# A change to a kernel

A Trainium2 kernel in Tile. Each change is traced through the code before it is run; then its result is given, and at the end why.

## The inputs

The reference program's inputs, by name, type and shape:

~~~text
x: float32 [32, 64, 256]
ctx_2048: float32 [32, 64, 256]
L0_attn_Wq: float32 [256, 256]
L0_attn_bq: float32 [256]
L0_attn_Wk: float32 [256, 256]
L0_attn_bk: float32 [256]
L0_attn_Wv: float32 [256, 256]
L0_attn_bv: float32 [256]
L0_xattn_W_q: float32 [64, 64]
L0_xattn_W_k: float32 [64, 64]
L0_xattn_W_v: float32 [64, 64]
L0_xattn_W_o: float32 [64, 64]
L0_ffn_gate_kernel: float32 [256, 8]
L0_ffn_w0_kernel: float32 [8, 256, 512]
L0_ffn_w1_kernel: float32 [8, 256, 512]
L0_ffn_wo_kernel: float32 [8, 512, 256]
~~~

## The kernel

This version passes the check below.

~~~python
from contextlib import ExitStack
import concourse.bass as bass
import concourse.tile as tile
from concourse import mybir
from concourse.masks import make_identity
from concourse._compat import with_exitstack
F32 = mybir.dt.float32
AF = mybir.ActivationFunctionType
ALU = mybir.AluOpType
AX = mybir.AxisListType
PSUM = bass.MemoryType.PSUM
P = 128
C = 256
S = 64
HD = 16
NE = 8
MLP = 512
EPS = 1e-5
NEG = -1.0e9
MASK0, HM16, HM32, LOWER, NCONST = 0, 128, 136, 140, 204
@with_exitstack
def kernel_body(
    ctx: ExitStack,
    tc: tile.TileContext,
    x: bass.AP,
    cx: bass.AP,
    wqkv: bass.AP,
    bqk: bass.AP,
    bv: bass.AP,
    wx: bass.AP,
    gate: bass.AP,
    w0: bass.AP,
    w1: bass.AP,
    wo: bass.AP,
    consts: bass.AP,
    out: bass.AP,
):
    nc = tc.nc
    NT = x.shape[0]
    NTILE = NT // P
    LEAD = 4
    DONE = object()
    TPC = 2
    NCHUNK = NTILE // TPC
    CT = TPC * P
    NB = 4
    BT = NT // NB
    TPB = BT // P
    NX = C // 8
    keep = ctx.enter_context(tc.tile_pool(name="keep", bufs=1))
    wexp = ctx.enter_context(tc.tile_pool(name="wexp", bufs=2))
    ident = keep.tile([P, P], F32, tag="ident", name="ident")
    make_identity(nc, ident)
    mhalf = keep.tile([P, TPC], F32, tag="mhalf", name="mhalf")
    nc.gpsimd.memset(mhalf, -0.5)
    cst = keep.tile([P, NCONST], F32, tag="cst", name="cst")
    w_sb = keep.tile([P, 2, 3, C], F32, tag="w_sb", name="w_sb")
    bqk_sb = keep.tile([P, 2, 2], F32, tag="bqk_sb", name="bqk_sb")
    bq4 = keep.tile([P, 2], F32, tag="bq4", name="bq4")
    bv_sb = keep.tile([P, C], F32, tag="bv_sb", name="bv_sb")
    wx_sb = keep.tile([P, 4, P], F32, tag="wx_sb", name="wx_sb")
    gate_sb = keep.tile([P, 2, NE], F32, tag="gate_sb", name="gate_sb")
    xr = [
        keep.tile([P, C], F32, tag=f"xr{t}", name=f"xr{t}") for t in range(NTILE)
    ]
    xnT3 = [
        keep.tile([P, 2, BT], F32, tag=f"xnT3_{b}", name=f"xnT3_{b}") for b in range(NB)
    ]
    comb = [
        keep.tile([P, TPC, NE], F32, tag=f"comb{c}", name=f"comb{c}")
        for c in range(NCHUNK)
    ]
    x_v = x.rearrange("(c t p) d -> c p t d", p=P, t=TPC)
    cx_v = cx.rearrange("(c t p) d -> c p t d", p=P, t=TPC)
    out_v = out.rearrange("(t p) d -> t p d", p=P)
    def load_expert(e):
        w0e = wexp.tile([P, 2, MLP], F32, tag="w0e", name=f"w0e{e}")
        w1e = wexp.tile([P, 2, MLP], F32, tag="w1e", name=f"w1e{e}")
        woe = wexp.tile([P, MLP // P, C], F32, tag="woe", name=f"woe{e}")
        nc.sync.dma_start(w0e, w0[e].rearrange("(k p) m -> p k m", p=P))
        nc.sync.dma_start(w1e, w1[e].rearrange("(k p) m -> p k m", p=P))
        nc.sync.dma_start(woe, wo[e].rearrange("(k p) d -> p k d", p=P))
        return w0e, w1e, woe
    experts = {}
    with tc.tile_pool(name="io", bufs=6) as io, tc.tile_pool(
        name="pa", bufs=2
    ) as pa, tc.tile_pool(name="blk", bufs=1) as blk, tc.tile_pool(
        name="sm", bufs=4
    ) as sm, tc.tile_pool(name="ps_b", bufs=2, space=PSUM) as ps_b, tc.tile_pool(
        name="ps_s", bufs=4, space=PSUM
    ) as ps_s:
        NV = 5
        v1 = [
            blk.tile([P, 2, 8, 2, HD + 1], F32, tag=f"v1_{i}", name=f"v1_{i}")
            for i in range(NV)
        ]
        v2 = [
            blk.tile([P, 2, 4, 2, NX + 1], F32, tag=f"v2_{i}", name=f"v2_{i}")
            for i in range(NV)
        ]
        for v, n in [(v, HD) for v in v1] + [(v, NX) for v in v2]:
            nc.gpsimd.memset(v, 0.0)
            for a in range(2):
                rows = slice(S * a, S * a + S)
                for b in range(2):
                    nc.gpsimd.memset(v[rows, b, :, a, n : n + 1], 1.0)
        def load_chunk(c):
            x_sb = io.tile([P, TPC, C], F32, tag="x_sb", name=f"x_sb{c}")
            nc.sync.dma_start(x_sb, x_v[c])
            cx_sb = io.tile([P, TPC, C], F32, tag="cx_sb", name=f"cx_sb{c}")
            nc.sync.dma_start(cx_sb, cx_v[c])
            return x_sb, cx_sb
        nc.gpsimd.memset(wx_sb, 0.0)
        loaded, projected, logits = {0: load_chunk(0)}, {}, {}
        nc.sync.dma_start(w_sb, wqkv.rearrange("(k p) w o -> p k w o", p=P))
        nc.sync.dma_start(bqk_sb, bqk)
        nc.sync.dma_start(bv_sb, bv.to_broadcast([P, C]))
        nc.sync.dma_start(cst, consts)
        for b in range(2):
            rows = slice(S * b, S * b + S)
            nc.sync.dma_start(wx_sb[rows, :, rows], wx)
        nc.sync.dma_start(gate_sb, gate.rearrange("(k p) e -> p k e", p=P))
        nc.vector.tensor_scalar_mul(bq4, bqk_sb[:, 0, :], 0.25)
        mask = cst[:, MASK0:HM16].rearrange("p (o k) -> p o k", o=2)
        hm16 = cst[:, HM16:HM32]
        hm32 = cst[:, HM32:LOWER]
        lower = cst[:, LOWER:NCONST].rearrange("p (e f) -> p e f", e=NE)
        def layernorm(ins, outs, tag):
            n = len(ins)
            mv = sm.tile([P, n, 2], F32, tag=f"mv{n}", name=f"mv_{tag}")
            for i, t in enumerate(ins):
                st = sm.tile([P, 6], F32, tag="st", name=f"st_{tag}_{i}")
                nc.vector.bn_stats(st, t)
                nc.vector.bn_aggr(mv[:, i, :], st)
            ve = sm.tile([P, n], F32, tag=f"ve{n}", name=f"ve_{tag}")
            nc.vector.tensor_scalar_add(ve, mv[:, :, 1], EPS)
            rs = sm.tile([P, n], F32, tag=f"rs{n}", name=f"rs_{tag}")
            nc.gpsimd.tensor_tensor(rs, ve, mhalf[:, :n], ALU.pow)
            for i, (t, o) in enumerate(zip(ins, outs)):
                nc.vector.tensor_scalar(
                    o, t, mv[:, i, 0:1], rs[:, i : i + 1], ALU.subtract, ALU.mult
                )
        def transposed(src, dst, tag):
            pt = ps_s.tile([P, 512], F32, tag="s", name=f"ptr_{tag}")
            for k in range(2):
                nc.tensor.transpose(
                    pt[:, k * P : k * P + P], src[:, k * P : k * P + P], ident
                )
            nc.scalar.copy(dst, pt[:, : 2 * P].rearrange("p (k t) -> p k t", k=2))
        def project(c):
            if c not in loaded:
                loaded[c] = load_chunk(c)
            x_sb, _ = loaded[c]
            xn = pa.tile([P, TPC, C], F32, tag="xn", name=f"xn{c}")
            layernorm(
                [x_sb[:, t, :] for t in range(TPC)],
                [xn[:, t, :] for t in range(TPC)],
                f"a{c}",
            )
            yield
            xnT = pa.tile([P, 2, CT], F32, tag="xnT", name=f"xnT{c}", bufs=3)
            for t in range(TPC):
                transposed(xn[:, t, :], xnT[:, :, t * P : t * P + P], f"a{c}_{t}")
            yield
            qT = pa.tile([P, 2, CT], F32, tag="qT", name=f"qT{c}", bufs=3)
            kT = pa.tile([P, 2, CT], F32, tag="kT", name=f"kT{c}", bufs=3)
            projected[c] = xnT, qT, kT
            for w in range(2):
                pq = ps_s.tile([P, 2, CT], F32, tag="s", name=f"pq_{c}_{w}")
                for o in range(2):
                    for k in range(2):
                        nc.tensor.matmul(
                            pq[:, o, :],
                            w_sb[:, k, w, o * P : o * P + P],
                            xnT[:, k, :],
                            start=k == 0,
                            stop=k == 1,
                        )
                    if w == 0:
                        nc.scalar.activation(
                            qT[:, o, :],
                            pq[:, o, :],
                            AF.Identity,
                            bias=bq4[:, o : o + 1],
                            scale=0.25,
                        )
                    else:
                        nc.scalar.activation(
                            kT[:, o, :],
                            pq[:, o, :],
                            AF.Identity,
                            bias=bqk_sb[:, 1, o : o + 1],
                        )
        def self_attention(n):
            c, t = divmod(n, TPC)
            xnT, qT, kT = projected[c]
            cols = slice(t * P, t * P + P)
            v = v1[n % NV]
            pv = ps_s.tile([P, 2, P], F32, tag="s", name=f"pv{n}")
            for b in range(2):
                for a in range(2):
                    for k in range(2):
                        nc.tensor.matmul(
                            pv[S * a : S * a + S, b, :],
                            xnT[:, k, t * P + S * b : t * P + S * b + S],
                            w_sb[:, k, 2, a * P : a * P + P],
                            start=k == 0,
                            stop=k == 1,
                        )
            for a in range(2):
                rows = slice(S * a, S * a + S)
                nc.vector.tensor_tensor(
                    v[rows, :, :, a, 0:HD],
                    pv[rows].rearrange("p b (h d) -> p b h d", d=HD),
                    bv_sb[rows, a * P : a * P + P]
                    .rearrange("p (h d) -> p h d", d=HD)
                    .unsqueeze(1)
                    .to_broadcast([S, 2, 8, HD]),
                    ALU.add,
                )
            kb = pa.tile([P, 2, 2, 8, S], F32, tag="kb", name=f"kb{n}")
            for o in range(2):
                nc.gpsimd.tensor_tensor(
                    kb[:, o],
                    kT[:, o, cols]
                    .rearrange("p (b k) -> p b k", b=2)
                    .unsqueeze(2)
                    .to_broadcast([P, 2, 8, S]),
                    hm16.unsqueeze(1).unsqueeze(3).to_broadcast([P, 2, 8, S]),
                    ALU.mult,
                )
            yield
            psc = ps_b.tile([P, 2, 8, S], F32, tag="b", name=f"psc{n}")
            for o in range(2):
                for b in range(2):
                    nc.tensor.matmul(
                        psc[S * b : S * b + S, o, :, :],
                        qT[:, o, t * P + S * b : t * P + S * b + S],
                        kb[:, o, b],
                        start=True,
                        stop=True,
                    )
            pr = pa.tile([P, 16, S], F32, tag="pr", name=f"pr{n}")
            nc.vector.tensor_tensor(
                pr.rearrange("p (o h) k -> p o h k", o=2),
                psc,
                mask.unsqueeze(2).to_broadcast([P, 2, 8, S]),
                ALU.add,
            )
            mx = sm.tile([P, 16], F32, tag="mx", name=f"mx{n}")
            nc.vector.tensor_reduce(mx, pr, AX.X, ALU.max)
            nc.gpsimd.tensor_tensor(
                pr, pr, mx.unsqueeze(2).to_broadcast([P, 16, S]), ALU.subtract
            )
            nc.scalar.activation(pr, pr, AF.Exp)
            yield
            prf = pr.rearrange("p h k -> p (h k)")
            ppt = ps_b.tile([P, 8, P], F32, tag="b", name=f"ppt{n}")
            for h in range(8):
                nc.tensor.transpose(ppt[:, h, :], prf[:, h * P : h * P + P], ident)
            pt = pa.tile([P, 8, P], F32, tag="pt", name=f"pt{n}")
            nc.scalar.copy(pt, ppt)
            yield
            po = ps_s.tile([P, 8, 2, HD + 1], F32, tag="s", name=f"po{n}")
            for h in range(8):
                for b in range(2):
                    nc.tensor.matmul(
                        po[S * b : S * b + S, h],
                        pt[:, h, S * b : S * b + S],
                        v[:, b, h],
                        start=True,
                        stop=True,
                    )
            pof = po.rearrange("p h a d -> p (h a) d")
            rd = sm.tile([P, 16], F32, tag="rd", name=f"rd{n}")
            nc.vector.reciprocal(rd, pof[:, :, HD])
            at = pa.tile([P, 16, HD], F32, tag="at", name=f"at{n}")
            nc.vector.tensor_tensor(
                at,
                pof[:, :, 0:HD],
                rd.unsqueeze(2).to_broadcast([P, 16, HD]),
                ALU.mult,
            )
            nc.gpsimd.tensor_tensor(
                xr[n], loaded[c][0][:, t, :], at.rearrange("p h d -> p (h d)"), ALU.add
            )
        def cross_attention(n):
            c, t = divmod(n, TPC)
            ctxt = loaded[c][1][:, t, :]
            v = v2[n % NV]
            xn2 = pa.tile([P, C], F32, tag="xn2", name=f"xn2_{n}", bufs=6)
            layernorm([xr[n]], [xn2], f"b{n}")
            yield
            pqk = ps_s.tile([P, 2, 2, P], F32, tag="s", name=f"pqk{n}")
            for w, src in ((1, ctxt), (0, xn2)):
                for k in range(2):
                    nc.tensor.matmul(
                        pqk[:, w, k, :],
                        src[:, k * P : k * P + P],
                        wx_sb[:, w, :],
                        start=True,
                        stop=True,
                    )
            qT2 = pa.tile([P, 2, P], F32, tag="qT2", name=f"qT2_{n}")
            nc.scalar.copy(qT2, pqk[:, 0])
            kb2 = pa.tile([P, 2, 2, 4, S], F32, tag="kb2", name=f"kb2_{n}")
            nc.vector.tensor_tensor(
                kb2.rearrange("p k b h e -> p (k b) h e"),
                pqk[:, 1]
                .rearrange("p k (b e) -> p (k b) e", b=2)
                .unsqueeze(2)
                .to_broadcast([P, 4, 4, S]),
                hm32.unsqueeze(1).unsqueeze(3).to_broadcast([P, 4, 4, S]),
                ALU.mult,
            )
            pv2 = ps_s.tile([P, 2, 4, NX], F32, tag="s", name=f"pv2_{n}")
            ctx_h = ctxt.rearrange("p (h a d) -> p a h d", a=2, d=NX)
            for b in range(2):
                for a in range(2):
                    nc.tensor.matmul(
                        pv2[S * a : S * a + S, b],
                        wx_sb[:, 2, S * b : S * b + S],
                        ctx_h[:, a],
                        start=True,
                        stop=True,
                    )
            for a in range(2):
                rows = slice(S * a, S * a + S)
                nc.scalar.copy(v[rows, :, :, a, 0:NX], pv2[rows])
            yield
            psc = ps_s.tile([P, 2, 4, S], F32, tag="s", name=f"psc2_{n}")
            for k in range(2):
                for b in range(2):
                    nc.tensor.matmul(
                        psc[S * b : S * b + S, k],
                        qT2[:, k, S * b : S * b + S],
                        kb2[:, k, b],
                        start=True,
                        stop=True,
                    )
            pscf = psc.rearrange("p k h e -> p (k h) e")
            mx = sm.tile([P, 8], F32, tag="mx2", name=f"mx2_{n}")
            nc.vector.tensor_reduce(mx, pscf, AX.X, ALU.max)
            pr = pa.tile([P, 8, S], F32, tag="pr2", name=f"pr2_{n}")
            nc.vector.tensor_tensor(
                pr, pscf, mx.unsqueeze(2).to_broadcast([P, 8, S]), ALU.subtract
            )
            nc.scalar.activation(pr, pr, AF.Exp, scale=float(NX) ** -0.5)
            yield
            prf = pr.rearrange("p h e -> p (h e)")
            ppt = ps_s.tile([P, 4, P], F32, tag="s", name=f"ppt2_{n}")
            for h in range(4):
                nc.tensor.transpose(ppt[:, h, :], prf[:, h * P : h * P + P], ident)
            pt = pa.tile([P, 4, P], F32, tag="pt2", name=f"pt2_{n}")
            nc.scalar.copy(pt, ppt)
            yield
            po = ps_s.tile([P, 4, 2, NX + 1], F32, tag="s", name=f"po2_{n}")
            for h in range(4):
                for b in range(2):
                    nc.tensor.matmul(
                        po[S * b : S * b + S, h],
                        pt[:, h, S * b : S * b + S],
                        v[:, b, h],
                        start=True,
                        stop=True,
                    )
            pof = po.rearrange("p h a d -> p (h a) d")
            rd = sm.tile([P, 8], F32, tag="rd2", name=f"rd2_{n}")
            nc.vector.reciprocal(rd, pof[:, :, NX])
            at = pa.tile([P, 8, NX], F32, tag="at2", name=f"at2_{n}")
            nc.vector.tensor_tensor(
                at, pof[:, :, 0:NX], rd.unsqueeze(2).to_broadcast([P, 8, NX]), ALU.mult
            )
            nc.gpsimd.tensor_tensor(
                xn2, xn2, at.rearrange("p h d -> p (h d)"), ALU.subtract
            )
            yield
            pw = ps_s.tile([P, C], F32, tag="s", name=f"pw{n}")
            nc.tensor.matmul(pw, wx_sb[:, 3, :], xn2, start=True, stop=True)
            nc.vector.tensor_tensor(xr[n], xr[n], pw, ALU.add)
        def gate_logits(n):
            c, t = divmod(n, TPC)
            xn3 = pa.tile([P, C], F32, tag="xn3", name=f"xn3_{n}")
            layernorm([xr[n]], [xn3], f"c{n}")
            yield
            b, at = n // TPB, n % TPB * P
            transposed(xn3, xnT3[b][:, :, at : at + P], f"c{n}")
            if t == 0:
                logits[c] = sm.tile([P, TPC, NE], F32, tag="lg", name=f"lg{c}")
            pg = ps_s.tile([P, NE], F32, tag="s", name=f"pg{n}")
            for k in range(2):
                nc.tensor.matmul(
                    pg,
                    xnT3[b][:, k, at : at + P],
                    gate_sb[:, k, :],
                    start=k == 0,
                    stop=k == 1,
                )
            nc.vector.tensor_copy(logits[c][:, t, :], pg)
        def route(c):
            lg = logits[c]
            full = [P, TPC, NE, NE]
            own = lg.unsqueeze(3).to_broadcast(full)
            other = lg.unsqueeze(2).to_broadcast(full)
            ahead = sm.tile(full, F32, tag="ahead", name=f"ahead{c}")
            tied = sm.tile(full, F32, tag="tied", name=f"tied{c}")
            nc.vector.tensor_tensor(tied, other, own, ALU.is_equal)
            nc.vector.tensor_tensor(
                tied, tied, lower.unsqueeze(1).to_broadcast(full), ALU.mult
            )
            nc.vector.tensor_tensor(ahead, other, own, ALU.is_gt)
            nc.vector.tensor_tensor(ahead, ahead, tied, ALU.add)
            rank = sm.tile([P, TPC, NE], F32, tag="rank", name=f"rank{c}")
            nc.vector.tensor_reduce(rank, ahead, AX.X, ALU.add)
            top = sm.tile([P, TPC], F32, tag="top", name=f"top{c}")
            nc.vector.tensor_reduce(top, lg, AX.X, ALU.max)
            wide = [P, TPC, NE]
            nc.vector.tensor_tensor(
                lg, lg, top.unsqueeze(2).to_broadcast(wide), ALU.subtract
            )
            nc.scalar.activation(lg, lg, AF.Exp)
            sel = sm.tile(wide, F32, tag="sel", name=f"sel{c}")
            nc.vector.scalar_tensor_tensor(sel, rank, 2.0, lg, ALU.is_lt, ALU.mult)
            den = sm.tile([P, TPC], F32, tag="den", name=f"den{c}")
            nc.vector.tensor_reduce(den, sel, AX.X, ALU.add)
            nc.vector.reciprocal(den, den)
            nc.vector.tensor_tensor(
                comb[c], sel, den.unsqueeze(2).to_broadcast(wide), ALU.mult
            )
        def tile_steps(n):
            yield from self_attention(n)
            yield
            yield from cross_attention(n)
            yield
            yield from gate_logits(n)
            if n % TPC == TPC - 1:
                yield
                route(n // TPC)
        active = []
        tick = 0
        while tick < NTILE + LEAD or active:
            c, late = divmod(tick, TPC)
            if late == 0 and c < NCHUNK:
                active.append(project(c))
                if 1 <= c <= 2:
                    experts[c - 1] = load_expert(c - 1)
            if 0 <= tick - LEAD < NTILE:
                active.append(tile_steps(tick - LEAD))
            active = [g for g in active if next(g, DONE) is not DONE]
            tick += 1
    with tc.tile_pool(name="inter", bufs=2) as ip, tc.tile_pool(
        name="sig", bufs=3
    ) as sp, tc.tile_pool(name="ps_h", bufs=2, space=PSUM) as ps_h, tc.tile_pool(
        name="ps_o", bufs=3, space=PSUM
    ) as ps_o:
        NM = MLP // P
        for e in range(NE):
            w0e, w1e, woe = experts[e] if e in experts else load_expert(e)
            for b in range(NB):
                it = ip.tile([P, NM, BT], F32, tag="it", name=f"it{e}_{b}")
                for m in range(NM):
                    h0 = ps_h.tile([P, BT], F32, tag="h0", name=f"h0_{e}_{b}_{m}")
                    h1 = ps_h.tile([P, BT], F32, tag="h1", name=f"h1_{e}_{b}_{m}")
                    for h, w in ((h0, w0e), (h1, w1e)):
                        for k in range(2):
                            nc.tensor.matmul(
                                h,
                                w[:, k, m * P : m * P + P],
                                xnT3[b][:, k, :],
                                start=k == 0,
                                stop=k == 1,
                            )
                    sg = sp.tile([P, BT], F32, tag="sg", name=f"sg{e}_{b}_{m}")
                    nc.scalar.activation(sg, h0, AF.Sigmoid)
                    nc.vector.tensor_tensor(sg, h0, sg, ALU.mult)
                    nc.vector.tensor_tensor(it[:, m, :], h1, sg, ALU.mult)
                for t in range(TPB):
                    n = b * TPB + t
                    po = ps_o.tile([P, C], F32, tag="o", name=f"eo{e}_{n}")
                    for m in range(NM):
                        nc.tensor.matmul(
                            po,
                            it[:, m, t * P : t * P + P],
                            woe[:, m, :],
                            start=m == 0,
                            stop=m == NM - 1,
                        )
                    nc.vector.scalar_tensor_tensor(
                        xr[n],
                        po,
                        comb[n // TPC][:, n % TPC, e : e + 1],
                        xr[n],
                        ALU.mult,
                        ALU.add,
                    )
                    if e == NE - 1:
                        nc.sync.dma_start(out_v[n], xr[n])
def _constants(np):
    pos = np.arange(S)
    kinds = []
    for shift in (0, 16):
        at = (pos - shift) % S
        seen = (at[:, None] // 32 == at[None, :] // 32) & (at[None, :] <= at[:, None])
        kinds.append(np.where(seen, 0.0, NEG))
    mask = np.tile(np.concatenate(kinds, 1), (2, 1))
    rows = np.arange(P)[:, None]
    hm16 = rows // 16 == np.arange(8)[None, :]
    hm32 = rows // 32 == np.arange(4)[None, :]
    lower = np.arange(NE)[None, :] < np.arange(NE)[:, None]
    lower = np.tile(lower.reshape(1, -1), (P, 1))
    return np.ascontiguousarray(
        np.concatenate([mask, hm16, hm32, lower], 1).astype(np.float32)
    )
_OUT = (32, 64, 256)
def kernel(**inputs):
    import numpy as np
    import concourse.bacc as bacc
    from concourse.bass_utils import run_bass_kernel_spmd
    i = {k: np.asarray(v) for k, v in inputs.items()}
    def by_parity(a):
        s = a.shape[:-1]
        a = a.reshape(*s, 8, 2, HD)
        return np.swapaxes(a, -3, -2).reshape(*s, C)
    wq, wk, wv = (i[f"L0_attn_W{n}"].T for n in "qkv")
    arrays = {
        "x": i["x"].reshape(-1, C),
        "cx": i["ctx_2048"].reshape(-1, C),
        "wqkv": np.stack([wq, wk, by_parity(wv)], 1),
        "bqk": np.stack(
            [i["L0_attn_bq"].reshape(2, P).T, i["L0_attn_bk"].reshape(2, P).T], 1
        ),
        "bv": by_parity(i["L0_attn_bv"].reshape(1, C)),
        "wx": np.stack([i[f"L0_xattn_W_{n}"].T for n in "qkvo"], 1),
        "gate": i["L0_ffn_gate_kernel"],
        "w0": i["L0_ffn_w0_kernel"],
        "w1": i["L0_ffn_w1_kernel"],
        "wo": i["L0_ffn_wo_kernel"],
        "consts": _constants(np),
    }
    nc = bacc.Bacc("TRN2", target_bir_lowering=False, num_devices=1)
    feed, args = {}, []
    for name, a in arrays.items():
        a = np.ascontiguousarray(a)
        feed[f"in_{name}"] = a
        args.append(
            nc.dram_tensor(
                f"in_{name}", a.shape, mybir.dt.from_np(a.dtype), kind="ExternalInput"
            ).ap()
        )
    rows = _OUT[0] * _OUT[1]
    args.append(nc.dram_tensor("out_0", (rows, C), F32, kind="ExternalOutput").ap())
    with tile.TileContext(nc) as tc:
        kernel_body(tc, *args)
    r = run_bass_kernel_spmd(nc, [feed], core_ids=[0])
    return r.results[0]["out_0"].reshape(_OUT)
~~~

## The check

Each version is built for the chip and then run in the instruction-level simulator with its race detector on. The run must end, and the outputs must be finite and agree with the reference within bounds. A version can fail by a data race, a semaphore race, a deadlock, NaN or inf, wrong values, a read of memory that it has not written, or a refusal by the build. The simulator fills memory that was never written with NaN and refuses most reads of bytes that still belong to an earlier tile. Tile gives a tile its slot at its first write; tiles of one tag take their slots in the order in which the code first writes them, while other ready work may be reordered; a deadlock over slots is found when the kernel is built.

## Change 1, to the kernel above

~~~diff
--- before.py
+++ after.py
@@ -5,6 +5,10 @@
 from concourse.masks import make_identity
 from concourse._compat import with_exitstack
 F32 = mybir.dt.float32
+F32R = mybir.dt.float32r
+BF16 = mybir.dt.bfloat16
+I32 = mybir.dt.int32
+U32 = mybir.dt.uint32
 AF = mybir.ActivationFunctionType
 ALU = mybir.AluOpType
 AX = mybir.AxisListType
@@ -17,7 +21,12 @@
 MLP = 512
 EPS = 1e-5
 NEG = -1.0e9
-MASK0, HM16, HM32, LOWER, NCONST = 0, 128, 136, 140, 204
+CAP = 640
+ROW = 265
+WCOL, ICOL = 256, 264
+MASK0, HM16, HM32, IOTA, EBASE, TOKEN, TRASH, POS, NCONST = (
+    0, 128, 136, 140, 148, 156, 172, 188, 188 + (2048 - CAP) // 128
+)
 @with_exitstack
 def kernel_body(
     ctx: ExitStack,
@@ -43,12 +52,14 @@
     TPC = 2
     NCHUNK = NTILE // TPC
     CT = TPC * P
-    NB = 4
-    BT = NT // NB
-    TPB = BT // P
+    NB = CAP // P
+    NOV = (NT - CAP) // P
+    NM = MLP // P
     NX = C // 8
     keep = ctx.enter_context(tc.tile_pool(name="keep", bufs=1))
+    wraw = ctx.enter_context(tc.tile_pool(name="wraw", bufs=1))
     wexp = ctx.enter_context(tc.tile_pool(name="wexp", bufs=2))
+    xs = nc.dram_tensor("routed_rows", (NE * NT, ROW), F32, kind="Internal").ap()
     ident = keep.tile([P, P], F32, tag="ident", name="ident")
     make_identity(nc, ident)
     mhalf = keep.tile([P, TPC], F32, tag="mhalf", name="mhalf")
@@ -60,29 +71,50 @@
     bv_sb = keep.tile([P, C], F32, tag="bv_sb", name="bv_sb")
     wx_sb = keep.tile([P, 4, P], F32, tag="wx_sb", name="wx_sb")
     gate_sb = keep.tile([P, 2, NE], F32, tag="gate_sb", name="gate_sb")
-    xr = [
-        keep.tile([P, C], F32, tag=f"xr{t}", name=f"xr{t}") for t in range(NTILE)
-    ]
-    xnT3 = [
-        keep.tile([P, 2, BT], F32, tag=f"xnT3_{b}", name=f"xnT3_{b}") for b in range(NB)
-    ]
-    comb = [
-        keep.tile([P, TPC, NE], F32, tag=f"comb{c}", name=f"comb{c}")
-        for c in range(NCHUNK)
-    ]
+    xr = {}
+    cum = [keep.tile([P, NE], BF16, tag=f"cum{i}", name=f"cum{i}") for i in range(2)]
+    tri = keep.tile([P, P], BF16, tag="tri", name="tri")
+    ones = keep.tile([P, P], BF16, tag="ones", name="ones")
+    count = keep.tile([P, NE], F32, tag="count", name="count")
+    beyond = keep.tile([P, 1], I32, tag="beyond", name="beyond")
+    pad = wraw.tile([P, NB, ROW], F32, tag="w0", name="pad")
     x_v = x.rearrange("(c t p) d -> c p t d", p=P, t=TPC)
     cx_v = cx.rearrange("(c t p) d -> c p t d", p=P, t=TPC)
     out_v = out.rearrange("(t p) d -> t p d", p=P)
+    def scatter(dst, index, src, group, **kw):
+        i = nc.gpsimd.indirect_dma_start(
+            out=dst,
+            out_offset=bass.IndirectOffsetOnAxis(ap=index, axis=0),
+            in_=src,
+            in_offset=None,
+            **kw,
+        ).ins
+        tc.declare_no_dep(i, group=group, reason="distinct rows")
+        tc.add_to_no_dep_group(group, i)
+    def split(hi, lo, src, low=None):
+        nc.scalar.copy(hi, src)
+        (low or nc.vector).tensor_tensor(lo, src, hi.bitcast(F32), ALU.subtract)
+    def load_raw(e):
+        raw = [
+            wraw.tile([P, 2, MLP], F32, tag="w0", name=f"w0_{e}"),
+            wraw.tile([P, 2, MLP], F32, tag="w1", name=f"w1_{e}"),
+            wraw.tile([P, NM, C], F32, tag="wo", name=f"wo_{e}"),
+        ]
+        for t, w in zip(raw, (w0, w1, wo)):
+            nc.sync.dma_start(t, w[e].rearrange("(k p) m -> p k m", p=P))
+        return raw
     def load_expert(e):
-        w0e = wexp.tile([P, 2, MLP], F32, tag="w0e", name=f"w0e{e}")
-        w1e = wexp.tile([P, 2, MLP], F32, tag="w1e", name=f"w1e{e}")
-        woe = wexp.tile([P, MLP // P, C], F32, tag="woe", name=f"woe{e}")
-        nc.sync.dma_start(w0e, w0[e].rearrange("(k p) m -> p k m", p=P))
-        nc.sync.dma_start(w1e, w1[e].rearrange("(k p) m -> p k m", p=P))
-        nc.sync.dma_start(woe, wo[e].rearrange("(k p) d -> p k d", p=P))
-        return w0e, w1e, woe
+        parts = []
+        for n, raw in zip(("w0", "w1", "wo"), load_raw(e)):
+            hl = [
+                wexp.tile(list(raw.shape), F32R, tag=f"{n}{i}", name=f"{n}{i}_{e}")
+                for i in "hl"
+            ]
+            split(*hl, raw)
+            parts.append(hl)
+        return parts
     experts = {}
-    with tc.tile_pool(name="io", bufs=6) as io, tc.tile_pool(
+    with tc.tile_pool(name="io", bufs=3) as io, tc.tile_pool(
         name="pa", bufs=2
     ) as pa, tc.tile_pool(name="blk", bufs=1) as blk, tc.tile_pool(
         name="sm", bufs=4
@@ -101,9 +133,9 @@
         for v, n in [(v, HD) for v in v1] + [(v, NX) for v in v2]:
             nc.gpsimd.memset(v, 0.0)
             for a in range(2):
-                rows = slice(S * a, S * a + S)
+                part = slice(S * a, S * a + S)
                 for b in range(2):
-                    nc.gpsimd.memset(v[rows, b, :, a, n : n + 1], 1.0)
+                    nc.gpsimd.memset(v[part, b, :, a, n : n + 1], 1.0)
         def load_chunk(c):
             x_sb = io.tile([P, TPC, C], F32, tag="x_sb", name=f"x_sb{c}")
             nc.sync.dma_start(x_sb, x_v[c])
@@ -111,20 +143,35 @@
             nc.sync.dma_start(cx_sb, cx_v[c])
             return x_sb, cx_sb
         nc.gpsimd.memset(wx_sb, 0.0)
-        loaded, projected, logits = {0: load_chunk(0)}, {}, {}
+        loaded, projected, logits, rows = {0: load_chunk(0)}, {}, {}, {}
         nc.sync.dma_start(w_sb, wqkv.rearrange("(k p) w o -> p k w o", p=P))
         nc.sync.dma_start(bqk_sb, bqk)
         nc.sync.dma_start(bv_sb, bv.to_broadcast([P, C]))
         nc.sync.dma_start(cst, consts)
         for b in range(2):
-            rows = slice(S * b, S * b + S)
-            nc.sync.dma_start(wx_sb[rows, :, rows], wx)
+            part = slice(S * b, S * b + S)
+            nc.sync.dma_start(wx_sb[part, :, part], wx)
         nc.sync.dma_start(gate_sb, gate.rearrange("(k p) e -> p k e", p=P))
         nc.vector.tensor_scalar_mul(bq4, bqk_sb[:, 0, :], 0.25)
         mask = cst[:, MASK0:HM16].rearrange("p (o k) -> p o k", o=2)
         hm16 = cst[:, HM16:HM32]
-        hm32 = cst[:, HM32:LOWER]
-        lower = cst[:, LOWER:NCONST].rearrange("p (e f) -> p e f", e=NE)
+        hm32 = cst[:, HM32:IOTA]
+        iota = cst[:, IOTA:EBASE]
+        ebase = cst[:, EBASE:TOKEN]
+        nc.gpsimd.memset(pad, 0.0)
+        nc.gpsimd.memset(cum[0], 0.0)
+        nc.gpsimd.memset(ones, 1.0)
+        nc.gpsimd.memset(tri, 1.0)
+        nc.gpsimd.affine_select(
+            out=tri, in_=tri, pattern=[[1, P]], compare_op=ALU.is_gt,
+            fill=0.0, base=0, channel_multiplier=-1,
+        )
+        nc.sync.dma_start(out_v[NTILE : NTILE + NB].rearrange("b p d -> p b d"), pad[:, :, :C])
+        nc.vector.tensor_copy(pad[:, :, ICOL], cst[:, TRASH : TRASH + NB])
+        for e in range(NE):
+            nc.sync.dma_start(
+                xs[e * NT : e * NT + CAP].rearrange("(b p) d -> p b d", p=P), pad
+            )
         def layernorm(ins, outs, tag):
             n = len(ins)
             mv = sm.tile([P, n, 2], F32, tag=f"mv{n}", name=f"mv_{tag}")
@@ -208,11 +255,11 @@
                             stop=k == 1,
                         )
             for a in range(2):
-                rows = slice(S * a, S * a + S)
+                part = slice(S * a, S * a + S)
                 nc.vector.tensor_tensor(
-                    v[rows, :, :, a, 0:HD],
-                    pv[rows].rearrange("p b (h d) -> p b h d", d=HD),
-                    bv_sb[rows, a * P : a * P + P]
+                    v[part, :, :, a, 0:HD],
+                    pv[part].rearrange("p b (h d) -> p b h d", d=HD),
+                    bv_sb[part, a * P : a * P + P]
                     .rearrange("p (h d) -> p h d", d=HD)
                     .unsqueeze(1)
                     .to_broadcast([S, 2, 8, HD]),
@@ -281,6 +328,7 @@
                 rd.unsqueeze(2).to_broadcast([P, 16, HD]),
                 ALU.mult,
             )
+            xr[n] = pa.tile([P, C], F32, tag="xr", name=f"xr{n}", bufs=9)
             nc.gpsimd.tensor_tensor(
                 xr[n], loaded[c][0][:, t, :], at.rearrange("p h d -> p (h d)"), ALU.add
             )
@@ -288,7 +336,7 @@
             c, t = divmod(n, TPC)
             ctxt = loaded[c][1][:, t, :]
             v = v2[n % NV]
-            xn2 = pa.tile([P, C], F32, tag="xn2", name=f"xn2_{n}", bufs=6)
+            xn2 = pa.tile([P, C], F32, tag="xn2", name=f"xn2_{n}", bufs=4)
             layernorm([xr[n]], [xn2], f"b{n}")
             yield
             pqk = ps_s.tile([P, 2, 2, P], F32, tag="s", name=f"pqk{n}")
@@ -325,8 +373,8 @@
                         stop=True,
                     )
             for a in range(2):
-                rows = slice(S * a, S * a + S)
-                nc.scalar.copy(v[rows, :, :, a, 0:NX], pv2[rows])
+                part = slice(S * a, S * a + S)
+                nc.scalar.copy(v[part, :, :, a, 0:NX], pv2[part])
             yield
             psc = ps_s.tile([P, 2, 4, S], F32, tag="s", name=f"psc2_{n}")
             for k in range(2):
@@ -380,53 +428,83 @@
             nc.vector.tensor_tensor(xr[n], xr[n], pw, ALU.add)
         def gate_logits(n):
             c, t = divmod(n, TPC)
-            xn3 = pa.tile([P, C], F32, tag="xn3", name=f"xn3_{n}")
+            nc.sync.dma_start(out_v[n], xr[n])
+            if t == 0:
+                rows[c] = pa.tile([P, TPC, ROW], F32, tag="rows", name=f"rows{c}", bufs=3)
+                logits[c] = sm.tile([P, TPC, NE], F32, tag="lg", name=f"lg{c}")
+            xn3 = rows[c][:, t, :C]
             layernorm([xr[n]], [xn3], f"c{n}")
             yield
-            b, at = n // TPB, n % TPB * P
-            transposed(xn3, xnT3[b][:, :, at : at + P], f"c{n}")
-            if t == 0:
-                logits[c] = sm.tile([P, TPC, NE], F32, tag="lg", name=f"lg{c}")
+            xnT3 = pa.tile([P, 2, P], F32, tag="xnT3", name=f"xnT3_{n}")
+            transposed(xn3, xnT3, f"c{n}")
             pg = ps_s.tile([P, NE], F32, tag="s", name=f"pg{n}")
             for k in range(2):
                 nc.tensor.matmul(
-                    pg,
-                    xnT3[b][:, k, at : at + P],
-                    gate_sb[:, k, :],
-                    start=k == 0,
-                    stop=k == 1,
+                    pg, xnT3[:, k, :], gate_sb[:, k, :], start=k == 0, stop=k == 1
                 )
             nc.vector.tensor_copy(logits[c][:, t, :], pg)
         def route(c):
-            lg = logits[c]
-            full = [P, TPC, NE, NE]
-            own = lg.unsqueeze(3).to_broadcast(full)
-            other = lg.unsqueeze(2).to_broadcast(full)
-            ahead = sm.tile(full, F32, tag="ahead", name=f"ahead{c}")
-            tied = sm.tile(full, F32, tag="tied", name=f"tied{c}")
-            nc.vector.tensor_tensor(tied, other, own, ALU.is_equal)
-            nc.vector.tensor_tensor(
-                tied, tied, lower.unsqueeze(1).to_broadcast(full), ALU.mult
-            )
-            nc.vector.tensor_tensor(ahead, other, own, ALU.is_gt)
-            nc.vector.tensor_tensor(ahead, ahead, tied, ALU.add)
-            rank = sm.tile([P, TPC, NE], F32, tag="rank", name=f"rank{c}")
-            nc.vector.tensor_reduce(rank, ahead, AX.X, ALU.add)
-            top = sm.tile([P, TPC], F32, tag="top", name=f"top{c}")
-            nc.vector.tensor_reduce(top, lg, AX.X, ALU.max)
-            wide = [P, TPC, NE]
-            nc.vector.tensor_tensor(
-                lg, lg, top.unsqueeze(2).to_broadcast(wide), ALU.subtract
-            )
-            nc.scalar.activation(lg, lg, AF.Exp)
-            sel = sm.tile(wide, F32, tag="sel", name=f"sel{c}")
-            nc.vector.scalar_tensor_tensor(sel, rank, 2.0, lg, ALU.is_lt, ALU.mult)
+            lg, row = logits[c], rows[c]
+            top = sm.tile([P, TPC, NE], F32, tag="top", name=f"top{c}")
+            arg = sm.tile([P, TPC, NE], U32, tag="arg", name=f"arg{c}")
+            for t in range(TPC):
+                nc.vector.max(top[:, t, :], lg[:, t, :])
+                nc.vector.max_index(arg[:, t, :], top[:, t, :], lg[:, t, :])
+            argf = sm.tile([P, TPC, 2], F32, tag="argf", name=f"argf{c}")
+            nc.vector.tensor_copy(argf, arg[:, :, 0:2])
+            full = [P, TPC, 2, NE]
+            hot = sm.tile(full, F32, tag="hot", name=f"hot{c}")
+            for t in range(TPC):
+                nc.vector.tensor_tensor(
+                    hot[:, t],
+                    iota.unsqueeze(1).to_broadcast([P, 2, NE]),
+                    argf[:, t].unsqueeze(2).to_broadcast([P, 2, NE]),
+                    ALU.is_equal,
+                )
+            sel = sm.tile([P, TPC, NE], BF16, tag="sel", name=f"sel{c}")
+            nc.vector.tensor_tensor(sel, hot[:, :, 0], hot[:, :, 1], ALU.add)
+            pos = ps_s.tile([P, TPC, NE], F32, tag="s", name=f"pos{c}")
+            for t in range(TPC):
+                nc.tensor.matmul(pos[:, t], ones, cum[0], start=True, stop=False)
+                for u in range(t):
+                    nc.tensor.matmul(pos[:, t], ones, sel[:, u], start=False, stop=False)
+                nc.tensor.matmul(pos[:, t], tri, sel[:, t], start=False, stop=True)
+            place = sm.tile([P, TPC, NE], F32, tag="place", name=f"place{c}")
+            nc.vector.tensor_tensor(
+                place, pos, ebase.unsqueeze(1).to_broadcast([P, TPC, NE]), ALU.add
+            )
+            slot = sm.tile([P, TPC, 2], F32, tag="slot", name=f"slot{c}")
+            for t in range(TPC):
+                nc.gpsimd.tensor_tensor(cum[0], cum[0], sel[:, t], ALU.add)
+                at = sm.tile([P, 2, NE], F32, tag="at", name=f"at{c}_{t}")
+                nc.vector.tensor_tensor(
+                    at, hot[:, t], place[:, t].unsqueeze(1).to_broadcast([P, 2, NE]), ALU.mult
+                )
+                nc.vector.tensor_reduce(slot[:, t], at, AX.X, ALU.add)
+            sloti = sm.tile([P, TPC, 2], I32, tag="sloti", name=f"sloti{c}")
+            nc.vector.tensor_copy(sloti, slot)
+            w = sm.tile([P, TPC, 2], F32, tag="w", name=f"w{c}")
+            nc.vector.tensor_tensor(
+                w, top[:, :, 0:2], top[:, :, 0:1].to_broadcast([P, TPC, 2]), ALU.subtract
+            )
+            nc.scalar.activation(w, w, AF.Exp)
             den = sm.tile([P, TPC], F32, tag="den", name=f"den{c}")
-            nc.vector.tensor_reduce(den, sel, AX.X, ALU.add)
+            nc.vector.tensor_tensor(den, w[:, :, 0], w[:, :, 1], ALU.add)
             nc.vector.reciprocal(den, den)
             nc.vector.tensor_tensor(
-                comb[c], sel, den.unsqueeze(2).to_broadcast(wide), ALU.mult
-            )
+                w, w, den.unsqueeze(2).to_broadcast([P, TPC, 2]), ALU.mult
+            )
+            for t in range(TPC):
+                nc.vector.tensor_tensor(
+                    hot[:, t], hot[:, t], w[:, t].unsqueeze(2).to_broadcast([P, 2, NE]), ALU.mult
+                )
+            nc.vector.tensor_tensor(
+                row[:, :, WCOL : WCOL + NE], hot[:, :, 0], hot[:, :, 1], ALU.add
+            )
+            nc.vector.tensor_copy(row[:, :, ICOL], cst[:, TOKEN + c * TPC : TOKEN + c * TPC + TPC])
+            for t in range(TPC):
+                for k in range(2):
+                    scatter(xs, sloti[:, t, k : k + 1], row[:, t], "rows")
         def tile_steps(n):
             yield from self_attention(n)
             yield
@@ -442,59 +520,165 @@
             c, late = divmod(tick, TPC)
             if late == 0 and c < NCHUNK:
                 active.append(project(c))
-                if 1 <= c <= 2:
-                    experts[c - 1] = load_expert(c - 1)
+                if c == 2:
+                    experts[0] = load_expert(0)
             if 0 <= tick - LEAD < NTILE:
                 active.append(tile_steps(tick - LEAD))
             active = [g for g in active if next(g, DONE) is not DONE]
             tick += 1
-    with tc.tile_pool(name="inter", bufs=2) as ip, tc.tile_pool(
-        name="sig", bufs=3
-    ) as sp, tc.tile_pool(name="ps_h", bufs=2, space=PSUM) as ps_h, tc.tile_pool(
-        name="ps_o", bufs=3, space=PSUM
+        pc = ps_s.tile([P, NE], F32, tag="s", name="pc")
+        nc.tensor.matmul(pc, ones, cum[0], start=True, stop=True)
+        nc.vector.tensor_copy(count, pc)
+        most = keep.tile([P, 1], F32, tag="most", name="most")
+        nc.vector.tensor_reduce(most, count, AX.X, ALU.max)
+        nc.vector.tensor_scalar(most, most, float(P - 1 - CAP), 0.0, ALU.add, ALU.max)
+        nc.vector.tensor_copy(beyond, most)
+        nc.vector.tensor_single_scalar(beyond, beyond, 7, op=ALU.arith_shift_right)
+    def swiglu(h0, h1, width, dst):
+        sg = sp.tile([P, width], F32, tag="sg", name="sg")
+        nc.scalar.activation(sg, h0, AF.Sigmoid)
+        nc.vector.tensor_tensor(sg, h0, sg, ALU.mult)
+        nc.vector.tensor_tensor(dst, h1, sg, ALU.mult)
+    with tc.tile_pool(name="xg", bufs=2) as xp, tc.tile_pool(
+        name="inter", bufs=2
+    ) as ip, tc.tile_pool(name="sig", bufs=3) as sp, tc.tile_pool(
+        name="ps_t", bufs=2, space=PSUM
+    ) as ps_t, tc.tile_pool(name="ps_h", bufs=2, space=PSUM) as ps_h, tc.tile_pool(
+        name="ps_o", bufs=2, space=PSUM
     ) as ps_o:
-        NM = MLP // P
+        NH = 2
+        W = CAP // NH
+        def fetch(e):
+            xg = xp.tile([P, NB, ROW], F32, tag="xg", name=f"xg{e}")
+            nc.sync.dma_start(
+                xg, xs[e * NT : e * NT + CAP].rearrange("(b p) d -> p b d", p=P)
+            )
+            ids = xp.tile([P, NB], I32, tag="ids", name=f"ids{e}")
+            nc.vector.tensor_copy(ids, xg[:, :, ICOL])
+            return xg, ids
+        def turn(e, xg):
+            xh = xp.tile([P, 2, CAP], F32R, tag="xh", name=f"xh{e}")
+            xl = xp.tile([P, 2, CAP], F32R, tag="xl", name=f"xl{e}")
+            for b in range(NB):
+                pt = ps_t.tile([P, 2, P], F32, tag="t", name=f"pt{e}_{b}")
+                for k in range(2):
+                    nc.tensor.transpose(pt[:, k], xg[:, b, k * P : k * P + P], ident)
+                at = slice(b * P, b * P + P)
+                split(xh[:, :, at], xl[:, :, at], pt)
+            return xh, xl
+        weights = {0: experts[0]}
+        got = {0: fetch(0)}
+        turned = {0: turn(0, got[0][0])}
         for e in range(NE):
-            w0e, w1e, woe = experts[e] if e in experts else load_expert(e)
+            if e + 1 < NE:
+                weights[e + 1] = load_expert(e + 1)
+                got[e + 1] = fetch(e + 1)
+            (w0h, w0l), (w1h, w1l), (woh, wol) = weights.pop(e)
+            xh, xl = turned.pop(e)
+            xg, ids = got.pop(e)
+            ith = ip.tile([P, NM, CAP], F32R, tag="ith", name=f"ith{e}")
+            itl = ip.tile([P, NM, CAP], F32R, tag="itl", name=f"itl{e}")
+            for c in range(NH):
+                at = slice(c * W, c * W + W)
+                for m in range(NM):
+                    of = slice(m * P, m * P + P)
+                    h0 = ps_h.tile([P, W], F32, tag="h0", name=f"h0_{e}_{c}_{m}")
+                    h1 = ps_h.tile([P, W], F32, tag="h1", name=f"h1_{e}_{c}_{m}")
+                    for h, wh, wl in ((h0, w0h, w0l), (h1, w1h, w1l)):
+                        terms = [
+                            (k, a, b) for k in range(2) for a, b in ((wh, xh), (wh, xl), (wl, xh))
+                        ]
+                        for i, (k, a, b) in enumerate(terms):
+                            nc.tensor.matmul(
+                                h, a[:, k, of], b[:, k, at], start=i == 0, stop=i == len(terms) - 1
+                            )
+                    it = sp.tile([P, W], F32, tag="it", name=f"it{e}_{c}_{m}")
+                    swiglu(h0, h1, W, it)
+                    split(ith[:, m, at], itl[:, m, at], it, nc.gpsimd)
+            if e + 1 < NE:
+                turned[e + 1] = turn(e + 1, got[e + 1][0])
             for b in range(NB):
-                it = ip.tile([P, NM, BT], F32, tag="it", name=f"it{e}_{b}")
-                for m in range(NM):
-                    h0 = ps_h.tile([P, BT], F32, tag="h0", name=f"h0_{e}_{b}_{m}")
-                    h1 = ps_h.tile([P, BT], F32, tag="h1", name=f"h1_{e}_{b}_{m}")
-                    for h, w in ((h0, w0e), (h1, w1e)):
+                at = slice(b * P, b * P + P)
+                po = ps_o.tile([P, C], F32, tag="o", name=f"po{e}_{b}")
+                terms = [
+                    (m, a, w) for m in range(NM) for a, w in ((ith, woh), (ith, wol), (itl, woh))
+                ]
+                for i, (m, a, w) in enumerate(terms):
+                    nc.tensor.matmul(
+                        po, a[:, m, at], w[:, m, :], start=i == 0, stop=i == len(terms) - 1
+                    )
+                y = sp.tile([P, C], F32, tag="y", name=f"y{e}_{b}", bufs=6)
+                nc.vector.tensor_scalar_mul(y, po, xg[:, b, WCOL + e : WCOL + e + 1])
+                scatter(out, ids[:, b : b + 1], y, f"out{e}", compute_op=ALU.add)
+    with tc.tile_pool(name="more", bufs=2) as mp, tc.tile_pool(
+        name="sig2", bufs=2
+    ) as sp, tc.tile_pool(name="ps_m", bufs=1, space=PSUM) as ps_m:
+        place = mp.tile([P, NE, NOV], F32, tag="place", name="place", bufs=1)
+        real = mp.tile([P, NE, NOV], F32, tag="real", name="real", bufs=1)
+        index = mp.tile([P, NE, NOV], I32, tag="index", name="index", bufs=1)
+        nth = cst[:, POS : POS + NOV]
+        for e in range(NE):
+            own = count[:, e : e + 1].to_broadcast([P, NOV])
+            nc.vector.tensor_tensor(real[:, e], nth, own, ALU.is_lt)
+            nc.vector.tensor_tensor(place[:, e], nth, own, ALU.min)
+            nc.vector.tensor_tensor(place[:, e], place[:, e], real[:, e], ALU.mult)
+            nc.vector.tensor_scalar_add(place[:, e], place[:, e], float(e * NT))
+        nc.vector.tensor_copy(index, place)
+        n = nc.values_load(beyond[:1, :1], min_val=0, max_val=NOV)
+        with tc.For_i(0, n, 1) as i:
+            for e in range(NE):
+                raw0, raw1, rawo = load_raw(e)
+                ix = mp.tile([P, 1], I32, tag="ix", name="ix")
+                nc.vector.tensor_copy(ix, index[:, e, bass.ds(i, 1)])
+                ok = mp.tile([P, 1], F32, tag="ok", name="ok")
+                nc.vector.tensor_copy(ok, real[:, e, bass.ds(i, 1)])
+                xg = mp.tile([P, ROW], F32, tag="xg", name="xg")
+                nc.gpsimd.indirect_dma_start(
+                    out=xg,
+                    out_offset=None,
+                    in_=xs,
+                    in_offset=bass.IndirectOffsetOnAxis(ap=ix[:, :1], axis=0),
+                )
+                weight = mp.tile([P, 1], F32, tag="weight", name="weight")
+                nc.vector.tensor_tensor(weight, ok, xg[:, WCOL + e : WCOL + e + 1], ALU.mult)
+                spare = cst[:, TRASH : TRASH + 1]
+                idf = mp.tile([P, 1], F32, tag="idf", name="idf")
+                nc.vector.tensor_tensor(idf, xg[:, ICOL : ICOL + 1], spare, ALU.subtract)
+                nc.vector.tensor_tensor(idf, idf, ok, ALU.mult)
+                nc.vector.tensor_tensor(idf, idf, spare, ALU.add)
+                ids = mp.tile([P, 1], I32, tag="ids", name="ids")
+                nc.vector.tensor_copy(ids, idf)
+                xt = mp.tile([P, 2, P], F32, tag="xt", name="xt")
+                pt = ps_m.tile([P, 2, P], F32, tag="t", name="pt")
+                for k in range(2):
+                    nc.tensor.transpose(pt[:, k], xg[:, k * P : k * P + P], ident)
+                nc.scalar.copy(xt, pt)
+                it = mp.tile([P, NM, P], F32, tag="it", name="it")
+                h0 = ps_m.tile([P, NM, P], F32, tag="h0", name="h0")
+                h1 = ps_m.tile([P, NM, P], F32, tag="h1", name="h1")
+                for h, w in ((h0, raw0), (h1, raw1)):
+                    for m in range(NM):
                         for k in range(2):
                             nc.tensor.matmul(
-                                h,
-                                w[:, k, m * P : m * P + P],
-                                xnT3[b][:, k, :],
-                                start=k == 0,
-                                stop=k == 1,
+                                h[:, m], w[:, k, m * P : m * P + P], xt[:, k],
+                                start=k == 0, stop=k == 1,
                             )
-                    sg = sp.tile([P, BT], F32, tag="sg", name=f"sg{e}_{b}_{m}")
-                    nc.scalar.activation(sg, h0, AF.Sigmoid)
-                    nc.vector.tensor_tensor(sg, h0, sg, ALU.mult)
-                    nc.vector.tensor_tensor(it[:, m, :], h1, sg, ALU.mult)
-                for t in range(TPB):
-                    n = b * TPB + t
-                    po = ps_o.tile([P, C], F32, tag="o", name=f"eo{e}_{n}")
-                    for m in range(NM):
-                        nc.tensor.matmul(
-                            po,
-                            it[:, m, t * P : t * P + P],
-                            woe[:, m, :],
-                            start=m == 0,
-                            stop=m == NM - 1,
-                        )
-                    nc.vector.scalar_tensor_tensor(
-                        xr[n],
-                        po,
-                        comb[n // TPC][:, n % TPC, e : e + 1],
-                        xr[n],
-                        ALU.mult,
-                        ALU.add,
+                flat = "p m t -> p (m t)"
+                swiglu(h0.rearrange(flat), h1.rearrange(flat), NM * P, it.rearrange(flat))
+                po = ps_m.tile([P, C], F32, tag="o", name="po")
+                for m in range(NM):
+                    nc.tensor.matmul(
+                        po, it[:, m], rawo[:, m, :], start=m == 0, stop=m == NM - 1
                     )
-                    if e == NE - 1:
-                        nc.sync.dma_start(out_v[n], xr[n])
+                y = mp.tile([P, C], F32, tag="y", name="y")
+                nc.vector.tensor_scalar_mul(y, po, weight)
+                nc.gpsimd.indirect_dma_start(
+                    out=out,
+                    out_offset=bass.IndirectOffsetOnAxis(ap=ids[:, :1], axis=0),
+                    in_=y,
+                    in_offset=None,
+                    compute_op=ALU.add,
+                )
 def _constants(np):
     pos = np.arange(S)
     kinds = []
@@ -506,11 +690,12 @@
     rows = np.arange(P)[:, None]
     hm16 = rows // 16 == np.arange(8)[None, :]
     hm32 = rows // 32 == np.arange(4)[None, :]
-    lower = np.arange(NE)[None, :] < np.arange(NE)[:, None]
-    lower = np.tile(lower.reshape(1, -1), (P, 1))
-    return np.ascontiguousarray(
-        np.concatenate([mask, hm16, hm32, lower], 1).astype(np.float32)
-    )
+    iota = np.tile(np.arange(NE), (P, 1))
+    token = rows + P * np.arange(16)[None, :]
+    spare = 2048 + token
+    nth = CAP + rows + P * np.arange((2048 - CAP) // P)[None, :]
+    parts = [mask, hm16, hm32, iota, 2048 * iota, token, spare, nth]
+    return np.ascontiguousarray(np.concatenate(parts, 1).astype(np.float32))
 _OUT = (32, 64, 256)
 def kernel(**inputs):
     import numpy as np
@@ -548,8 +733,8 @@
             ).ap()
         )
     rows = _OUT[0] * _OUT[1]
-    args.append(nc.dram_tensor("out_0", (rows, C), F32, kind="ExternalOutput").ap())
+    args.append(nc.dram_tensor("out_0", (rows + CAP, C), F32, kind="ExternalOutput").ap())
     with tile.TileContext(nc) as tc:
         kernel_body(tc, *args)
     r = run_bass_kernel_spmd(nc, [feed], core_ids=[0])
-    return r.results[0]["out_0"].reshape(_OUT)
+    return r.results[0]["out_0"][:rows].reshape(_OUT)
~~~

### Trace

1. The diff, hunk by hunk.
 - Constants: `CAP = 640`, `ROW = 265`. The `cst` columns become mask 128, hm16 8, hm32 4, iota 8, ebase 8, token 16, trash 16, pos 11, so 199 in all.
 - Pools: `wraw` (bufs=1, tags w0, w1, wo) and `wexp` with six F32R tags. `io` goes from bufs=6 to bufs=3.
 - `keep`: `xnT3` and `comb` leave; `cum`, `tri`, `ones`, `count`, `beyond` and `pad` (wraw, tag w0) arrive.
 - DRAM: `xs` (16384 x 265), and `out` grows to 2688 rows.
 - Slices are renamed from `rows` to `part`.
 - `xr[n]` becomes a `pa` tile with bufs=9, and `xn2` goes from bufs=6 to bufs=4.
 - `gate_logits` and `route`: `rows` tiles (bufs=3), max and max_index, prefix matmuls, scatters.
 - `load_expert(0)` runs at c == 2.
 - The expert phase uses F32R halves and accumulating scatters. A `For_i` handles overflow.

2. Constants. The host concatenation gives 128+8+4+8+8+16+16+11 = 199, which equals `NCONST` = 188 + 1408//128 = 199. NT = 2048, NTILE = 16, NB = 5, and 16 + 5 = 21 blocks of `out` = 2688 rows. This closes.

3. Is a closed-over `rows` still used as a slice? The four `rows = slice(...)` sites (v init, wx_sb, self and cross attention) all become `part`. `rows[c]` is written in `gate_logits` at t == 0, before `route` reads it. This closes.

4. Prefix ranks. `affine_select` keeps 1 where f - p > 0, so `tri` is strict. For c=0, t=0: ones·cum[0] = 0, plus the tri term. For t=1: cum, plus ones·sel[:,0], plus tri·sel[:,1]. The `cum[0]` adds come after all the pos matmuls. Counts per partition stay at or below 16, exact in BF16. Group t=0 in the bank has finished before t=1 sets start. The Trainium skill says start clears bits and not data, so pos[:,0] survives. `pos` is read by VectorE only. This closes.

5. Slots. Expert 7's largest place is 7*2048 + 2047 = 16383, inside `xs`. `pad` covers rows e*2048 to e*2048+639, so `fetch` reads only written rows. Pad ids 2048+128b+p are distinct across blocks, so each `out{e}` scatter group names distinct rows. How `add_to_no_dep_group` carries ordering to later readers is not printed, and nothing is concluded from it.

6. F32R split. `nc.scalar.copy(hi, src)` writes F32R, and `lo` is written by a subtract into F32R. In `turn` the subtract has one PSUM input (`pt`) and one SBUF input. The GpSimd form reads `it` and `ith`, both SBUF. GpSimd therefore never touches PSUM. This closes.

7. PSUM banks. Phase one: ps_b 2 x 4096 B = 4 banks, plus ps_s 4, so 8. Phase two: t 2, h0 2, h1 2, o 2, so 8. Phase three: 4. This closes.

8. SBUF in phase one, each tile rounded up to 32 B.
 - pa: xn 4096, xnT/qT/kT 18432, kb 16384, pr 8192, pt 8192, at 2048, xr 9216, xn2 4096, qT2 2048, kb2 8192, pr2 4096, pt2 4096, at2 2048, rows 6432, xnT3 2048. Sum 99616.
 - wexp 12 x 4096 = 49152; wraw 5312+4096+4096 = 13504; io 3 x 4096 = 12288.
 - blk 5 x (2176+2112) = 21440; keep about 11360; sm about 4224.
 - The total is 211584. The Trainium skill's SBUF page gives about 208 KiB usable. It fits by about 1.2 KB.

9. Tick schedule, needed for the reduced buffers. `project(c)` first runs at tick 2c (load, layernorm), transposes at 2c+1, and does q/k at 2c+2. Tile n starts at tick n+4. Its self stages are at n+4, n+5, n+6 and n+7, and the `xr[n]` write is at n+7. Cross stages run n+8 to n+13, gate at n+14 and n+15, route at n+16 for odd n. Within a tick, older generators go first.

10. `xr`, bufs=9: written at n+7, last read at n+14. xr[n+9] is written at n+16, after that. This closes.

11. `xn2`, bufs=4: written at n+8, last read by `pw` at n+13. xn2_{n+4} is first written at n+12, before the code issues `pw{n}`. Does this lock? `pw{n}` is the first tag "s" tile of tile n at tick n+13, and `pqk{n+4}` comes later in that same tick. The tag "s" tiles between the blocked layernorm and `pw{n}` are those of tiles n+5 and n+8 and of a projection, and none reads xn2_{n+4}. Other ready work may overtake the blocked write, so taken alone it resolves.

12. `io`, bufs=3. x_sb0, x_sb1 and x_sb2 fill the three slots (before the loop, tick 2, tick 4). At tick 6 `project(3)` calls `load_chunk(3)`, so x_sb3 needs x_sb0's slot. Who still reads x_sb0? `nc.gpsimd.tensor_tensor(xr[n], loaded[c][0][:, t, :], ...)`, for tile 0 at tick 7 and tile 1 at tick 8. So the DMA into x_sb3 waits for a read that the code places two ticks later. Can that read be hoisted?

13. The read for tile 1 needs `at1`, which needs `po1`, a `ps_s` tile of tag "s" first written at tick 8. At tick 7 `project(3)` calls `transposed(xn[:, t, :], ...)`, which first writes `ptr_a3_0` and `ptr_a3_1`, also tag "s". Both come before `po1` in code order, and tiles of one tag are first written in that order. `ptr_a3_0` transposes xn3, which the layernorm computes from x_sb3.

14. The circle: x_sb3 waits for the release of x_sb0; that waits for the `xr[1]` add; that waits for `po1`; `po1` waits behind `ptr_a3_0` in tag "s"; `ptr_a3_0` waits for xn3; xn3 waits for x_sb3. Could `po1` precede it after all? Tile 1 at tick 7 is in its third stage (`ppt1`, tag "b", and `pt`), ending at a `yield`. `project(3)` runs next in that tick, and `po1` comes only at tick 8. Tile 0's `po0` at tick 7 does precede `ptr_a3_0`, but that frees only half of x_sb0's readers. With bufs=6 the reuse of x_sb0 was x_sb6 at tick 12, after tick 8 and after the cx_sb0 readers at tick 9 and 10, so no such edge existed.

15. Remaining places. For cx_sb3, `pv2_1` at tick 10 is the last reader of cx_sb0; its own first consumer is far later (tile 6). `wraw` tag w0: `pad` has its last DMA before `w0_0` at tick 4. The overflow loop clamps places to e*NT where `real` is 0, so it reads written rows. `beyond` is (max(count-513, 0)) >> 7, at most 11. Nothing there comes earlier.

16. Weighing. The circle of step 14 holds in every order that respects first writes per tag, and it is met while the kernel is built. The narrow SBUF total is the competing risk, but it adds up below the limit. The unseen no-dep group handling would matter only later. The forecast is a deadlock over slots, from the `x_sb` buffers cut to three against tag "s".

Verdict before the run: it deadlocks (chance of passing: 13 in 100).

### Result

The version deadlocked.

~~~text
DeadlockException: Deadlock detected!
Tile x_sb3_395 (needed by I-396, InstDMACopy from kernel.py::141) is waiting for a slot of tag 'x_sb' of pool 'io' (bufs=3); all of that tag's slots are held by x_sb0_164, x_sb1_230, x_sb2_291.
Tile cx_sb3_397 (needed by I-398, InstDMACopy from kernel.py::143) is waiting for a slot of tag 'cx_sb' of pool 'io' (bufs=3); all of that tag's slots are held by cx_sb0_166, cx_sb1_232, cx_sb2_293.
Tile w1h_2_3595 (needed by I-3597, InstTensorCopy from kernel.py::95) is waiting for a slot of tag 'w1h' of pool 'wexp' (bufs=2); all of that tag's slots are held by w1h_0_267, w1h_1_3286.
Tile w1_3_3895 (needed by I-3898, InstDMACopy from kernel.py::104) is waiting for a slot of tag 'w1' of pool 'wraw' (bufs=1); all of that tag's slots are held by w1_2_3586.
Tile wo_3_3896 (needed by I-3899, InstDMACopy from kernel.py::104) is waiting for a slot of tag 'wo' of pool 'wraw' (bufs=1); all of that tag's slots are held by wo_2_3587.
Tile woh_2_3599 (needed by I-3601, InstTensorCopy from kernel.py::95) is waiting for a slot of tag 'woh' of pool 'wexp' (bufs=2); all of that tag's slots are held by woh_0_271, woh_1_3290.
Tile w0_3_3894 (needed by I-3897, InstDMACopy from kernel.py::104) is waiting for a slot of tag 'w0' of pool 'wraw' (bufs=1); all of that tag's slots are held by w0_2_3585.
Tile w0h_2_3591 (needed by I-3593, InstTensorCopy from kernel.py::95) is waiting for a slot of tag 'w0h' of pool 'wexp' (bufs=2); all of that tag's slots are held by w0h_0_263, w0h_1_3282.
Tile pt3_656 (needed by I-657, InstTensorCopy from kernel.py::309) is waiting for a slot of tag 'pt' of pool 'pa' (bufs=2); all of that tag's slots are held by pt1_459, pt2_553.
Tile psc5_778 (needed by I-779, InstMatmult from kernel.py::283) is waiting for a slot of tag 'b' of pool 'ps_b' (bufs=2); all of that tag's slots are held by ppt3_647, ppt4_767.
If the tiles on a line above must be live at the same time, raise bufs= for their tag or give some of them another tag.
[cut]
~~~

## Trying a fix

Steps 12 to 14 found it: x_sb3_395 wants a slot while x_sb0_164, x_sb1_230 and x_sb2_291 hold all three. pt3_656 waits because pt1_459 is still held: po1 has not read it. The repair can place po1 before ptr_a3_0; starting tiles one tick earlier does this without SBUF.

~~~diff
--- before.py
+++ after.py
@@ -48,5 +48,5 @@
     NT = x.shape[0]
     NTILE = NT // P
-    LEAD = 4
+    LEAD = 3
     DONE = object()
     TPC = 2
~~~

Tile 1 now issues po1 at tick 7, ahead of project(3) in the active list, so ptr_a3_0 follows it; every later chunk repeats this order. Tile 2c starts at tick 2c+3, after q/k at 2c+2. cx_sb3 waits until tick 9 but is first read at tick 14. SBUF stays at 211584 by the trace's sum. Its narrow margin and untested expert-phase code, including the no-dependency groups, are the risks. Chance of passing: 77 in 100.

The patched version passed the check.

The run confirms that with `LEAD = 3` every slot wait resolves at `bufs=3`, and that the expert-phase code passes the check; it does not show behaviour on a chip, where the patched version was not run. The patch cures the fault and keeps the whole change. It gives up one tick between a projection and its tiles. Four `x_sb` buffers are another place, but their 2048 B exceed the about 1,200 B left.

## Why change 1 failed

The deciding rule is the check's stated one: first writes within a tag keep code order. A load may wait for a reader that the code places later, but not if that reader needs a tile of a tag in which the load's own consumer comes first. Before the change `bufs=6` protected these lines: the slot of `x_sb0` was next asked for at tick 12, after all its readers.

On a chip. The build stops while the instructions are being ordered, so no program exists and nothing reaches a chip.

The trace in hindsight. Steps 12 to 14 decided it, and by the real cause. The patched version keeps `bufs=3` and moves only the start of the tiles, and it passes, which bears out the `po1` link that the message does not print.

Step 11 is false where it lists the tag "s" tiles before `pw{n}` as "those of tiles n+5 and n+8 and of a projection". At tick n+13, before `pw{n}`, tile n-2 also takes `ptr_c` and `pg`, and `route` after tile n-3, when odd, takes `pos`. None reads `xn2` of tile n+4, so its conclusion stands. The patched version keeps `xr` at 9 buffers and `xn2` at 4 and passes, in agreement with steps 10 and 11.

The space sum of step 8 recounts to 211584 B. Step 5 left the no-dep group handling open; the patched version passes with it unchanged, so the check finds no race there.

To carry over. When a change lowers `bufs` of a loaded tile, compare the tick at which its slot is next asked for with the tick of its last reader. Where the request comes first, check whether that reader needs a tile of a shared tag that queues behind the new load's own consumer.
